# A change to a kernel

A Trainium2 kernel in raw Bass. Each change is traced through the code before it is run; then its result is given, and at the end why.

## The inputs

From the reference program:

~~~python
kernel_name = 'mk_metaformer_d2_conv_nchw256_r2_059149'
~~~

The reference program's inputs, by name, type and shape:

~~~text
x: float32 [16, 128, 32, 32]
L0_conv_router_w1: float32 [8, 128]
L0_conv_router_b1: float32 [8]
L0_conv_router_w2: float32 [4, 8]
L0_conv_router_b2: float32 [4]
L0_conv_expert_w: float32 [4, 128, 128, 3, 3]
L0_conv_expert_gn_gamma: float32 [4, 128]
L0_conv_expert_gn_beta: float32 [4, 128]
L0_conv_shared_w: float32 [128, 128]
L0_conv_shared_gn_gamma: float32 [128]
L0_conv_shared_gn_beta: float32 [128]
L0_ffn_router_w: float32 [8, 128]
L0_ffn_w1: float32 [8, 341, 128]
L0_ffn_w2: float32 [8, 128, 341]
L0_ffn_w3: float32 [8, 341, 128]
L1_conv_w1: float32 [128, 128]
L1_conv_b1: float32 [128]
L1_conv_w2: float32 [1152, 128]
L1_conv_b2: float32 [1152]
L1_ffn_gate_w: float32 [128, 8]
L1_ffn_gate_b: float32 [8]
L1_ffn_w1: float32 [8, 128, 512]
L1_ffn_b1: float32 [8, 512]
L1_ffn_w2: float32 [8, 512, 128]
L1_ffn_b2: float32 [8, 128]
~~~

## The kernel

This version passes the check below. Parts that the changes do not touch are left out, as marked.

~~~python
from contextlib import ExitStack
import numpy as np
import concourse.bass as bass
from concourse import mybir
F32 = mybir.dt.float32
F16 = mybir.dt.float16
BF16 = mybir.dt.bfloat16
I32 = mybir.dt.int32
ALU = mybir.AluOpType
ACT = mybir.ActivationFunctionType
AX_X = mybir.AxisListType.X
P = 128
IMAGES, C, H, W = 16, 128, 32, 32
PIX = H * W
# ... lines 15 to 17 left out
HP, WP = H + 2, W + 2
TAPS = 9
# ... lines 20 to 28 left out
ROW = 132
REG = TOKENS + TILE
SLOTS = E * REG + TILE
TILES0 = 2 * TOKENS // TILE + E
# ... lines 33 to 39 stand in the diff
NS = 7
class Img:
    def __init__(self, q, k, per=2):
        self.b = q * per + k
# ... lines 44 to 50 left out
def some(value):
    return not isinstance(value, int) or value > 0
def upto(value, last):
    return min(value, last) if isinstance(value, int) else value
def sweep(eng, n, step, line=None, count=0, per=2):
# ... lines 56 to 81 left out
    def step(self):
        self.n += 1
        return self.base + self.n
# ... lines 85 to 92 left out
def bcast(ap, n):
    return ap.unsqueeze(2).to_broadcast([ap.shape[0], ap.shape[1], n])
def build(nc, a, out):
    slots = nc.dram_tensor("slot_rows", (SLOTS, ROW), F32, kind="Internal").ap()
    back0 = nc.dram_tensor("ffn0_rows", (2 * TOKENS, C), F32, kind="Internal").ap()
    parked = nc.dram_tensor("conv1_weights", (P, (1 + TAPS) * P), F32, kind="Internal").ap()
    back1 = nc.dram_tensor("ffn1_rows", (TOKENS, C), F32, kind="Internal").ap()
    ctx = ExitStack()
    with ctx:
        def sb(name, shape, dt=F32):
            return ctx.enter_context(nc.sbuf_tensor(name, shape, dt))
# ... lines 104 to 106 left out
        def sem(name):
            if name not in sems:
                sems[name] = ctx.enter_context(nc.semaphore(name))
            return sems[name]
        tokens = sb("tokens", [P, NT, C])
        wa_h = sb("wa_h", [P, EC * TAPS * P], F16)
        wa_l = sb("wa_l", [P, EC * TAPS * P], F16)
        ws_h = sb("ws_h", [P, P], F16)
        ws_l = sb("ws_l", [P, P], F16)
        wb1_h = sb("wb1_h", [P, E * HID0P], F16)
        wb1_l = sb("wb1_l", [P, E * HID0P], F16)
        wb3_h = sb("wb3_h", [P, E * HID0P], F16)
        wb3_l = sb("wb3_l", [P, E * HID0P], F16)
        wb2_h = sb("wb2_h", [P, E * NJ0 * C], F16)
        wb2_l = sb("wb2_l", [P, E * NJ0 * C], F16)
        wd1_h = sb("wd1_h", [P, E * HID1], F16)
        wd1_l = sb("wd1_l", [P, E * HID1], F16)
# ... lines 124 to 130 stand in the diff
                n = -(-int(np.prod(shape)) * (2 if dt in (F16, BF16) else 4) // 4)
                ap = tensor[:, used[0]:used[0] + n]
                used[0] += n
                assert used[0] <= tensor.shape[1], (used[0], tensor.shape)
# ... lines 135 to 142 left out
        t = carve(small)
        ident = t([P])
# ... lines 145 to 155 left out
        b2_taps = t([TAPS])
# ... lines 157 to 159 left out
        fills = fill.to_broadcast([P, QT, ROW])
# ... lines 161 to 164 left out
        scale = t([2 * NS])
# ... lines 166 to 176 left out
        eidx = t([2, 2], I32)
# ... lines 178 to 193 left out
        mask = t([TPI, E], BF16)
        msum = t([E])
        msum16 = t([E], BF16)
# ... lines 197 to 203 stand in the diff
        ntm = tA([TPI, C])
        nT = ntm.rearrange("p t c -> p (t c)")
        rows = [tA([TPI, ROW]) for _ in range(2)]
# ... lines 207 to 210 left out
        pad_h = [tA([HP, WP], F16) for _ in range(2)]
        pad_l = [tA([HP, WP], F16) for _ in range(2)]
        act_o = [tA([PIX]) for _ in range(2)]
        acc = [tA([PIX]) for _ in range(2)]
        tC = carve(work)
# ... lines 216 to 223 stand in the diff
        xh = [tB([TILE], F16) for _ in range(2)]
        xl = [tB([TILE], F16) for _ in range(2)]
        sg = [tB([TILE]) for _ in range(2)]
        g32 = [tB([TILE]) for _ in range(4)]
        gh = [tB([NJ1, TILE], F16) for _ in range(2)]
        gl = [tB([NJ1, TILE], F16) for _ in range(2)]
# ... lines 230 to 242 left out
        finite = tF([PIX], I32)
# ... lines 244 to 246 left out
        nat_a = tN([EC, C * TAPS])
# ... lines 248 to 253 left out
        nat_c2 = tN([TAPS, P])
# ... lines 255 to 258 left out
        cw_stage = tD([(1 + TAPS) * P])
        cw = wa_h[:, 0:2 * (1 + TAPS) * P].bitcast(F32)
        VEC = dict(eg=0, eb=4, sg=8, sb=9, cb1=10, fb2=11, rw0=19, rw1=27, fb1=35, end=67)
        def vec(name, i=0, n=1):
            return vecs[:, VEC[name] + i:VEC[name] + i + n]
        psum = ctx.enter_context(nc.psum_tensor("banks", [P, 8, 512], F32))
        tp = psum[:, 0:2, :].rearrange("p a b -> p (a b)")
        tp_tok = tp.rearrange("p (t c) -> p t c", t=TPI)
        pair = [psum[:, 2:4, :].rearrange("p a b -> p (a b)"), psum[:, 4:6, :].rearrange("p a b -> p (a b)")]
        def of(j):
            return 0 if j == 2 else 1
        sm_a = psum[:, 6, :]
# ... lines 271 to 273 left out
        taps_of = nat_a.rearrange("p e (c k) -> p e k c", k=TAPS)
        blocks = [taps_of[:, e, k, :] for e in range(EC) for k in range(TAPS)]
# ... lines 276 to 292 left out
        def _(sp):
# ... lines 294 to 328 left out
            for i in range(TOKENS // TILE):
                sp.dma_start(back1[i * TILE:(i + 1) * TILE, :].rearrange("(q p) c -> p q c", p=P),
                             fill[:, :, 0:C].to_broadcast([P, QT, C])).then_inc(sem("zeroed"), 16)
# ... lines 332 to 405 left out
        def _(pool_e):
# ... lines 407 to 414 left out
            pool_e.memset(ident, 0.0).then_inc(sem("pool_steps"), 1)
# ... lines 416 to 453 left out
            def tile_step(p, i, n, dst, limit):
                if live(i, n):
# ... lines 456 to 460 left out
                    pool_e.tensor_copy(idg[i.v][:, :, 0:1].bitcast(I32), xt[i.u][:, :, C:C + 1]).then_inc(sem(p + "ids_copied"), 1)
                    pool_e.tensor_copy(idg[i.v][:, :, 1:2], xt[i.u][:, :, C + 1:C + 2]).then_inc(sem(p + "ids_copied"), 1)
                old = i + (-2)
                if live(old, n):
# ... lines 465 to 467 left out
                    for qq in range(QT):
                        pool_e.indirect_dma_start(
                            dst, bass.IndirectOffsetOnAxis(ap=idg[old.v][:, qq, 0:1].bitcast(I32), axis=0),
# ... lines 471 to 485 left out
            def c_step(i):
                nxt = i + 1
                if isinstance(i.b, int) and i.b == -1:
                    sum_rows(nxt)
                if live(i + 2, IMAGES):
# ... lines 491 to 505 stand in the diff
        def _(pe):
            pe.wait_ge(sem("pool_steps"), 6)
            pe.wait_ge(sem("const_ready"), 3)
            pe.wait_ge(sem("setup_loaded"), 16 * LOADS)
            pe.transpose(sm_a[:, 0:VEC["end"]], nat_v[0:VEC["end"], :], ident[0:VEC["end"], 0:VEC["end"]])
            pe.transpose(sm_a[0:8, 128:128 + EC], nat_r2[0:EC, :], ident[0:EC, 0:EC]).then_inc(sem("pe_turned"), 1)
            for g, (ins, _) in enumerate(plain):
                for j, x in enumerate(ins):
                    ins_ = pe.transpose(psum[:, g, j * P:(j + 1) * P], x, ident)
                ins_.then_inc(sem("plain_done"), 1)
            pe.wait_ge(sem("scale_steps"), 1)
            pe.transpose(sm_b[0:NS, 0:P], mx, ident).then_inc(sem("pe_turned"), 1)
            pe.wait_ge(sem("scale_steps"), 2)
            pe.matmul(sm_b[:, 128:128 + 2 * NS], ones_f[0:NS, :], spread[0:NS, :], start=True, stop=True).then_inc(sem("pe_turned"), 1)
            for g, (ins, _, _, _) in enumerate(groups):
# ... lines 521 to 524 left out
                for j, x in enumerate(ins):
                    ins_ = pe.transpose(psum[:, g % 6, j * P:(j + 1) * P], x, ident)
# ... lines 527 to 529 left out
            def turn(dst, blocks):
                for tt, x in enumerate(blocks):
                    last = pe.transpose(dst[:, tt * P:(tt + 1) * P], x, ident)
                return last
# ... lines 534 to 537 left out
            def route_turn(p, i):
                pe.wait_ge(sem(p + "rows_ready"), i.b + 1)
                turn(tp, [rows[row_buffer(p, i, 0)][:, tt, 0:C] for tt in range(TPI)]).then_inc(sem(p + "nT_done"), 1)
            def logits(p, i, w):
# ... lines 542 to 544 left out
                for tt in range(TPI):
                    last = pe.matmul(sm_b[:, tt * E:(tt + 1) * E], nT[:, tt * P:(tt + 1) * P], w, start=True, stop=True)
                last.then_inc(sem(p + "logits_done"), 1)
            def positions(p, i):
# ... lines 549 to 552 left out
                for tt in range(TPI - 1):
                    later = mask[:, tt:tt + 1, :].to_broadcast([P, TPI - 1 - tt, E])
                    pe.matmul(pos[:, (tt + 1) * E:].rearrange("p (t e) -> p t e", e=E), ones, later, start=False, stop=False)
                before = msum16.unsqueeze(1).to_broadcast([P, TPI, E])
                pe.matmul(pos.rearrange("p (t e) -> p t e", e=E), ones, before, start=False, stop=True).then_inc(sem(p + "pos_done"), 1)
            def group_mean(i, j):
# ... lines 559 to 561 left out
                elif j == 1:
                    pe.wait_ge(sem("A_h8"), upto(i.b + 2, IMAGES))
                elif j == 2:
                    pe.wait_ge(sem("A_gn_read0"), upto(i.b + 2, IMAGES))
                pe.matmul(sm_a[:, 0:2], group, me2[:, of(j), :], start=True, stop=True).then_inc(sem(f"A_gn_done{j}"), 1)
            def conv_half(i, j, half, regs, taps=range(TAPS)):
                dst = pair[of(j)][:, half * 512:(half + 1) * 512]
                h0 = half * (H // 2)
# ... lines 570 to 573 left out
                for k in taps:
                    dy, dx = k // 3, k % 3
                    rhs = [x[i.u][:, h0 + dy:h0 + dy + H // 2, dx:dx + W] for x in (pad_h, pad_l)]
                    ws = [x[:, bass.ds(e * (TAPS * P) + k * P, P)] for x in (wa_h, wa_l)]
                    last = three(dst, *ws, *rhs, k == 0, k == TAPS - 1)
                return last
            def a_step(i):
                older, old, nxt = i + (-2), i + (-1), i + 1
                regs = []
                if live(nxt, IMAGES):
# ... lines 584 to 586 left out
                    turn(tp, [xcm[nxt.u][:, tt * P:(tt + 1) * P] for tt in range(TPI)]).then_inc(sem("A_xt_done"), 1)
# ... lines 588 to 601 left out
                if live(old, IMAGES):
                    pe.wait_ge(sem("A_acc2"), old.b + 1)
                    pe.wait_ge(sem("A_ntm"), upto(old.b + 3, IMAGES))
                    turn(tp, [acc[old.u][:, tt * P:(tt + 1) * P] for tt in range(TPI)]).then_inc(sem("A_tok_done"), 1)
                if live(i, IMAGES):
                    conv_half(i, 1, 1, regs, range(5, TAPS)).then_inc(sem("A_conv_done1"), 1)
                if live(nxt, IMAGES):
# ... lines 609 to 611 left out
                    turn(tp, [ntm[:, tt, :] for tt in range(TPI)]).then_inc(sem("A_cm_done"), 1)
# ... lines 613 to 616 left out
                if live(nxt, IMAGES):
# ... lines 618 to 620 left out
                    pe.matmul(sm_a[0:8, 8:9], vec("rw1", 0, 8), pool[:, nxt.u, :], start=True, stop=True).then_inc(sem("A_r1_done"), 1)
# ... lines 622 to 625 left out
                if live(nxt, IMAGES):
# ... lines 627 to 629 left out
                    pe.matmul(sm_a[:, 16:16 + EC], hb[0:8, nxt.u, :], w2r[0:8, :], start=True, stop=True).then_inc(sem("A_r2_done"), 1)
# ... lines 631 to 633 left out
                if live(old, IMAGES):
                    pe.wait_ge(sem("A_padl_done"), upto(old.b + 3, IMAGES))
# ... lines 636 to 648 left out
                if live(i, IMAGES):
                    conv_half(i, 2, 1, regs, range(4, TAPS)).then_inc(sem("A_conv_done2"), 1)
            sweep(pe, IMAGES, a_step)
            def counts(p):
                pe.wait_ge(sem(p + "msum"), IMAGES)
                pe.matmul(sm_a[:, 32:32 + E], ones, msum16, start=True, stop=True).then_inc(sem(p + "counts_done"), 1)
            def ffn(p, n, nj, gated, w1, w3, w2):
# ... lines 656 to 658 left out
                def up(i, j, e):
# ... lines 660 to 665 left out
                    last = three(dst, *ws, xh[i.u], xl[i.u], True, True)
                    if gated:
                        ws = [x[:, bass.ds(e * (nj * P) + j * P, P)] for x in w3]
                        last = three(psum[:, 3 + 2 * m, :], *ws, xh[i.u], xl[i.u], True, True)
                    last.then_inc(sem(p + "up_done"), 1)
                def step(i):
                    nxt, old, older = i + 1, i + (-1), i + (-2)
                    if live(nxt, n):
                        pe.wait_ge(sem(f"{p}xt_loaded{nxt.u}"), nxt.h * 16 + 16)
                        if some(nxt.b - 1):
                            pe.wait_ge(sem(p + "xl_done"), nxt.b - 1)
                        turn(tbank[nxt.u], [xt[nxt.u][:, qq, 0:C] for qq in range(QT)]).then_inc(sem(p + "xt_done"), 1)
                    if live(i, n):
                        e = pe.value_load(tab_i[0:1, 1, bass.ds(i.b, 1)], min_val=0, max_val=E - 1)
                        pe.wait_ge(sem(p + "xl_done"), i.b + 1)
                        up(i, 0, e)
                    if live(older, n):
                        pe.wait_ge(sem(p + "y_copied"), older.b + 1)
                        if some(older.b):
                            pe.wait_ge(sem(p + "yt_ready"), older.b)
                        turn(ytbank, [ysb[:, qq * P:(qq + 1) * P] for qq in range(QT)]).then_inc(sem(p + "yt_done"), 1)
                    if live(i, n):
                        for j in range(1, nj):
                            up(i, j, e)
                    if live(old, n):
                        f = pe.value_load(tab_i[0:1, 1, bass.ds(old.b, 1)], min_val=0, max_val=E - 1)
                        pe.wait_ge(sem(p + "gl_done"), (old.b + 1) * nj)
                        if some(old.b):
                            pe.wait_ge(sem(p + "y_copied"), old.b)
                        for j in range(nj):
                            ws = [x[:, bass.ds(f * (nj * C) + j * C, C)] for x in w2]
                            last = three(ybank, *ws, gh[old.u][:, j, :], gl[old.u][:, j, :], j == 0, j == nj - 1)
                        last.then_inc(sem(p + "y_done"), 1)
                pe.wait_ge(sem(p + "table_ready"), 1)
                sweep(pe, n, step, per=4)
            counts("A_")
            ffn("B_", TILES0, NJ0, True, (wb1_h, wb1_l), (wb3_h, wb3_l), (wb2_h, wb2_l))
            def tap(i, k):
# ... lines 704 to 714 stand in the diff
                older, old, nxt = i + (-2), i + (-1), i + 1
                if live(i, IMAGES):
                    pe.wait_ge(sem("C_border_done"), i.b * 4 + 4)
                    if some(i.b - 1):
                        pe.wait_ge(sem("C_conv_copied"), i.b - 1)
                    tap(i, 0)
                if live(old, IMAGES):
                    pe.wait_ge(sem("C_conv_copied"), old.b + 1)
                    if some(old.b):
                        pe.wait_ge(sem("C_nT_copied"), old.b)
                    turn(tp, [cacc[:, tt * P:(tt + 1) * P] for tt in range(TPI)]).then_inc(sem("C_tok_done"), 1)
# ... lines 726 to 730 left out
                if live(nxt, IMAGES):
# ... lines 732 to 734 left out
                    turn(tp, [ntm[:, tt, :] for tt in range(TPI)]).then_inc(sem("C_cm_done"), 1)
# ... lines 736 to 738 left out
                if live(nxt, IMAGES):
                    pe.wait_ge(sem("C_inside"), nxt.b + 1)
                    if some(nxt.b):
                        pe.wait_ge(sem("C_wd_read"), nxt.b)
                    pe.matmul(sm_a[:, 0:1], cw[:, 0:P], pool[:, nxt.u, :], start=True, stop=True).then_inc(sem("C_h_done"), 1)
                if live(i, IMAGES):
                    tap(i, 6)
                if live(nxt, IMAGES):
                    pe.wait_ge(sem("C_gelu"), nxt.b + 1)
                    for k in range(TAPS):
# ... lines 749 to 755 stand in the diff
                if live(old, IMAGES):
                    logits("C_", old, gate1_w)
                if live(i, IMAGES):
# ... lines 759 to 763 left out
            def f_step(i):
                if live(i, IMAGES):
# ... lines 766 to 768 left out
                    turn(pair[i.u], [osum[i.u][:, tt * P:(tt + 1) * P] for tt in range(TPI)]).then_inc(sem("F_turned"), 1)
            sweep(pe, IMAGES, f_step)
        @block.scalar
        def _(act):
            act.wait_ge(sem("pe_turned"), 1)
            act.activation(vecs, sm_a[:, 0:VEC["end"]], ACT.Copy)
            act.activation(w2r[0:8, :], sm_a[0:8, 128:128 + EC], ACT.Copy).then_inc(sem("vecs_ready"), 1)
            for g, (ins, dst) in enumerate(plain):
                act.wait_ge(sem("plain_done"), g + 1)
                act.activation(dst, psum[:, g, 0:len(ins) * P], ACT.Copy).then_inc(sem("plain_copied"), 1)
            act.wait_ge(sem("scale_steps"), 3)
            for nat, s, hi in ((nat_d1.rearrange("p e f -> p (e f)"), D1, wd1_h), (nat_d2.rearrange("p e j c -> p (e j c)"), D2, wd2_h)):
                act.activation(hi[:, :], nat, ACT.Copy, scale=scale[:, NS + s:NS + s + 1]).then_inc(sem("direct_hi"), 1)
            for g, (ins, s, hi, _) in enumerate(groups):
                act.wait_ge(sem("group_done"), g + 1)
                act.activation(hi, psum[:, g % 6, 0:len(ins) * P], ACT.Copy, scale=scale[:, NS + s:NS + s + 1]).then_inc(sem("group_hi"), 1)
            def normalise(p, i, dst, src, s, what):
                for tt in range(TPI):
                    last = act.activation(dst(tt), src(tt), ACT.Identity, scale=s.rstd[:, tt:tt + 1], bias=s.bias[:, tt:tt + 1])
                last.then_inc(sem(p + what), 1)
# ... lines 789 to 798 left out
            def route_copy(p, i):
                act.wait_ge(sem(p + "nT_done"), i.b + 1)
                act.activation(nT, tp, ACT.Copy).then_inc(sem(p + "nT_copied"), 1)
# ... lines 802 to 804 left out
            def a_silu(i, j):
# ... lines 806 to 811 left out
                act.activation(act_o[par], pair[par], ACT.Silu, scale=gsb[:, par, 0:1], bias=gsb[:, par, 1:2]).then_inc(sem(f"A_silu{j}"), 1)
            def a_step(i):
# ... lines 814 to 821 left out
                if live(old, IMAGES):
# ... lines 823 to 825 left out
                    act.activation(dst, tp_tok, ACT.Copy).then_inc(sem("A_tok_copied"), 1)
# ... lines 827 to 834 left out
                if live(nxt, IMAGES):
                    act.wait_ge(sem("A_r1_done"), nxt.b + 1)
                    act.activation(h8[0:8, nxt.u, :], sm_a[0:8, 8:9], ACT.Silu, scale=1.0 / PIX, bias=b1r[0:8, :]).then_inc(sem("A_h8"), 1)
# ... lines 838 to 850 left out
                if live(old, IMAGES):
                    if some(old.b):
                        act.wait_ge(sem("A_scattered_rows1"), old.b * (16 * TPI))
                    act.activation(rows[1][:, :, 0:C], rows[0][:, :, 0:C], ACT.Copy).then_inc(sem("A_rows2_ready"), 1)
            sweep(act, IMAGES, a_step)
            def ffn(p, n, nj, gated, out_scale):
                nb = 2 if gated else 4
                def step(i):
                    nxt, old, older = i + 1, i + (-1), i + (-2)
                    if live(older, n):
                        act.wait_ge(sem(p + "y_done"), older.b + 1)
                        if some(older.b):
                            act.wait_ge(sem(p + "yt_done"), older.b)
                        if gated:
                            act.activation(ysb, psum[:, 6, :], ACT.Copy, scale=out_scale).then_inc(sem(p + "y_copied"), 1)
                        else:
                            apart(act)
                            f = act.value_load(tab_i[0:1, 1, bass.ds(older.b, 1)], min_val=0, max_val=E - 1)
                            act.activation(ysb, psum[:, 6, :], ACT.Identity, scale=out_scale,
                                           bias=vecs[:, bass.ds(f + VEC["fb2"], 1)]).then_inc(sem(p + "y_copied"), 1)
                    if live(nxt, n):
                        act.wait_ge(sem(p + "xt_done"), nxt.b + 1)
                        if some((nxt.b - 1) * nj):
                            act.wait_ge(sem(p + "up_done"), (nxt.b - 1) * nj)
                        act.activation(xh[nxt.u], psum[:, nxt.u, :], ACT.Copy).then_inc(sem(p + "xh_done"), 1)
                    if live(i, n):
                        if not gated:
                            e = act.value_load(tab_i[0:1, 1, bass.ds(i.b, 1)], min_val=0, max_val=E - 1)
                        for j in range(nj):
                            c = i.b * nj + j
                            m = (i.u * nj + j) % nb
                            act.wait_ge(sem(p + "up_done"), c + 1)
                            if gated:
                                if some(c - 1):
                                    act.wait_ge(sem(p + "g_done"), c - 1)
                                act.activation(sg[m], psum[:, 2 + 2 * m, :], ACT.Silu, scale=scale[:, S1:S1 + 1]).then_inc(sem(p + "silu"), 1)
                                if j:
                                    high(i, j - 1, c - 1)
                            else:
                                if some(c + 1 - nj):
                                    act.wait_ge(sem(p + "gl_done"), c + 1 - nj)
                                act.activation(g32[j], psum[:, 2 + m, :], ACT.Relu,
                                               bias=b1s[:, bass.ds(e * nj + j, 1)]).then_inc(sem(p + "up_read"), 1)
                        if gated:
                            high(i, nj - 1, i.b * nj + nj - 1)
                def high(i, j, c):
# ... lines 897 to 899 left out
                    act.activation(gh[i.u][:, j, :], g32[j], ACT.Copy).then_inc(sem(p + "gh_done"), 1)
                sweep(act, n, step, per=4)
            ffn("B_", TILES0, NJ0, True, y0_scale)
            def c_step(i):
                old, nxt = i + (-1), i + 1
                if live(nxt, IMAGES):
# ... lines 906 to 911 left out
                        act.wait_ge(sem("C_cm_done"), nxt.b)
                    apart(act)
                    tok = lambda tt: tokens[:, bass.ds(nxt.b * TPI + tt, 1), :].rearrange("p a c -> p (a c)")
                    normalise("C_", nxt, lambda tt: ntm[:, tt, :], tok, image_stats, "ntm")
# ... lines 916 to 922 stand in the diff
                if live(old, IMAGES):
                    route_rows("C_", old)
                    route_copy("C_", old)
                if live(i, IMAGES):
# ... lines 927 to 933 stand in the diff
            ffn("D_", TILES1, NJ1, False, y1_scale)
            def f_step(i):
                if live(i, IMAGES):
# ... lines 937 to 939 left out
                    act.activation(ocm[i.u], pair[i.u], ACT.Copy).then_inc(sem("F_out_ready"), 1)
            sweep(act, IMAGES, f_step)
        @block.vector
        def _(dve):
# ... lines 944 to 947 left out
            for col, x in ((SA, nat_a), (SS, nat_s), (S1, nat_b1), (S3, nat_b3), (S2, nat_b2), (D1, nat_d1), (D2, nat_d2)):
                x = x if len(x.shape) == 2 else x.rearrange("p a b -> p (a b)") if len(x.shape) == 3 else x.rearrange("p a b c -> p (a b c)")
                dve.tensor_reduce(mx[:, col:col + 1], x, AX_X, ALU.max, apply_absolute_value=True).then_inc(sem("dve_steps"), 1)
                dve.wait_ge(sem("dve_steps"), L.step())
            dve.tensor_reduce(gtmp[:, 0, :], vec("fb1", 0, 32), AX_X, ALU.max, apply_absolute_value=True).then_inc(sem("dve_steps"), 1)
            dve.wait_ge(sem("dve_steps"), L.step())
# ... lines 954 to 956 left out
            mi = m.bitcast(I32)
            sc, si = gmean[0:NS, 0, 0:1], gmean[0:NS, 0, 1:2]
            dve.reduce_max(m, sm_b[0:NS, 0:P], AX_X).then_inc(sem("dve_steps"), 1)
            dve.wait_ge(sem("dve_steps"), L.step())
            dve.tensor_scalar(m, m, 1e-30, None, ALU.max).then_inc(sem("dve_steps"), 1)
            dve.wait_ge(sem("dve_steps"), L.step())
            dve.tensor_scalar(mi, mi, 0x7F800000, None, ALU.bitwise_and).then_inc(sem("dve_steps"), 1)
            dve.wait_ge(sem("dve_steps"), L.step())
            dve.tensor_scalar(sc, m, 2.0, None, ALU.mult).then_inc(sem("dve_steps"), 1)
            dve.wait_ge(sem("dve_steps"), L.step())
            dve.tensor_scalar(si.bitcast(I32), sc.bitcast(I32), -1.0, float(0x7F000000), ALU.mult, ALU.add).then_inc(sem("dve_steps"), 1)
            dve.wait_ge(sem("dve_steps"), L.step())
            dve.tensor_scalar(spread[0:NS, 0:NS], ident[0:NS, 0:NS], sc, None, ALU.mult).then_inc(sem("dve_steps"), 1)
            dve.wait_ge(sem("dve_steps"), L.step())
            dve.tensor_scalar(spread[0:NS, NS:2 * NS], ident[0:NS, 0:NS], si, None, ALU.mult).then_inc(sem("scale_steps"), 1)
            dve.wait_ge(sem("pe_turned"), 3)
            dve.tensor_copy(scale, sm_b[:, 128:128 + 2 * NS]).then_inc(sem("scale_steps"), 1)
            dve.wait_ge(sem("scale_steps"), 3)
            def s_(c):
                return scale[:, c:c + 1]
            for n, c in enumerate((SA, SS)):
                dve.scalar_tensor_tensor(out=neg_sq[:, n:n + 1], in0=s_(c), scalar=-1.0, in1=s_(c), op0=ALU.mult, op1=ALU.mult).then_inc(sem("dve_steps"), 1)
                dve.wait_ge(sem("dve_steps"), L.step())
            dve.tensor_tensor(y0_scale, s_(S1), s_(S3), ALU.mult).then_inc(sem("dve_steps"), 1)
            dve.wait_ge(sem("dve_steps"), L.step())
            dve.tensor_tensor(y0_scale, y0_scale, s_(S2), ALU.mult).then_inc(sem("dve_steps"), 1)
            dve.wait_ge(sem("dve_steps"), L.step())
            dve.tensor_tensor(y1_scale, s_(D1), s_(D2), ALU.mult).then_inc(sem("dve_steps"), 1)
            dve.wait_ge(sem("dve_steps"), L.step())
            dve.tensor_scalar(gam[:, 0, 0:EC], vec("eg", 0, EC), s_(SA), None, ALU.mult).then_inc(sem("dve_steps"), 1)
            dve.wait_ge(sem("dve_steps"), L.step())
            dve.tensor_scalar(gam[:, 0, EC:EC + 1], vec("sg"), s_(SS), None, ALU.mult).then_inc(sem("dve_steps"), 1)
            dve.wait_ge(sem("dve_steps"), L.step())
            dve.tensor_copy(gam[:, 2, 0:EC], vec("eb", 0, EC))
            dve.tensor_copy(gam[:, 2, EC:EC + 1], vec("sb"))
            dve.tensor_scalar(gam[:, 1, :], gam[:, 0, :], -1.0, None, ALU.mult).then_inc(sem("dve_steps"), 1)
            dve.wait_ge(sem("dve_steps"), L.step())
            dve.tensor_scalar(b1s, vec("fb1", 0, E * NJ1), scale[:, NS + D1:NS + D1 + 1], None, ALU.mult).then_inc(sem("dve_steps"), 1)
            dve.wait_ge(sem("dve_steps"), L.step())
            dve.wait_ge(sem("const_ready"), 9)
            dve.tensor_scalar(first_slot, first_slot, 2.0, None, ALU.mult).then_inc(sem("dve_steps"), 1)
            dve.wait_ge(sem("dve_steps"), L.step())
            dve.memset(msum, 0.0).then_inc(sem("dve_steps"), 1)
            dve.wait_ge(sem("dve_steps"), L.step())
            dve.memset(msum16, 0.0).then_inc(sem("dve_steps"), 1)
            dve.wait_ge(sem("dve_steps"), L.step())
            dve.tensor_copy(idf, iota_t).then_inc(sem("dve_steps"), 1)
            dve.wait_ge(sem("dve_steps"), L.step())
            for n, (nat, s, hi, lo) in enumerate(((nat_d1.rearrange("p e f -> p (e f)"), D1, wd1_h, wd1_l),
                                                  (nat_d2.rearrange("p e j c -> p (e j c)"), D2, wd2_h, wd2_l))):
                dve.wait_ge(sem("direct_hi"), n + 1)
                dve.scalar_tensor_tensor(out=lo[:, :], in0=nat, scalar=scale[:, NS + s:NS + s + 1], in1=hi[:, :], op0=ALU.mult, op1=ALU.subtract).then_inc(sem("dve_steps"), 1)
                dve.wait_ge(sem("dve_steps"), L.step())
            for g, (ins, s, hi, lo) in enumerate(groups):
                dve.wait_ge(sem("group_hi"), g + 1)
                dve.scalar_tensor_tensor(out=lo, in0=psum[:, g % 6, 0:len(ins) * P], scalar=scale[:, NS + s:NS + s + 1],
                                         in1=hi, op0=ALU.mult, op1=ALU.subtract).then_inc(sem("group_split"), 1)
# ... lines 1014 to 1016 left out
            def rsqrt(r, v, tmp):
                dve.tensor_scalar(r.bitcast(I32), v.bitcast(I32), -0.5, MAGIC, ALU.mult, ALU.add).then_inc(sem("dve_steps"), 1)
                seen = L.step()
                yield
                dve.wait_ge(sem("dve_steps"), seen)
                for _ in range(3):
                    dve.scalar_tensor_tensor(out=tmp, in0=r, scalar=-0.5, in1=r, op0=ALU.mult, op1=ALU.mult).then_inc(sem("dve_steps"), 1)
                    seen = L.step()
                    yield
                    dve.wait_ge(sem("dve_steps"), seen)
                    dve.tensor_tensor(tmp, tmp, v, ALU.mult).then_inc(sem("dve_steps"), 1)
                    seen = L.step()
                    yield
                    dve.wait_ge(sem("dve_steps"), seen)
                    dve.scalar_tensor_tensor(out=r, in0=tmp, scalar=1.5, in1=r, op0=ALU.add, op1=ALU.mult).then_inc(sem("dve_steps"), 1)
                    seen = L.step()
                    yield
                    dve.wait_ge(sem("dve_steps"), seen)
            def rsqrt_column(r, v, half, tmp):
                dve.tensor_scalar(r.bitcast(I32), v.bitcast(I32), -0.5, MAGIC, ALU.mult, ALU.add)
                dve.tensor_scalar(half, v, -0.5, None, ALU.mult).then_inc(sem("dve_steps"), 1)
                seen = L.step()
                yield
                dve.wait_ge(sem("dve_steps"), seen)
                for _ in range(3):
                    dve.scalar_tensor_tensor(out=tmp, in0=r, scalar=half, in1=r, op0=ALU.mult, op1=ALU.mult).then_inc(sem("dve_steps"), 1)
                    seen = L.step()
                    yield
                    dve.wait_ge(sem("dve_steps"), seen)
                    dve.scalar_tensor_tensor(out=r, in0=tmp, scalar=1.5, in1=r, op0=ALU.add, op1=ALU.mult).then_inc(sem("dve_steps"), 1)
                    seen = L.step()
                    yield
                    dve.wait_ge(sem("dve_steps"), seen)
            def token_stats(x, eps, s, done):
                for tt in range(TPI):
                    last = dve.bn_stats(s.st[:, tt, :], x(tt))
                last.then_inc(sem("dve_steps"), 1)
                seen = L.step()
                yield
                dve.wait_ge(sem("dve_steps"), seen)
                apart(dve)
                for tt in range(TPI):
                    last = dve.bn_aggr(s.mv[:, tt, :], s.st[:, tt, :])
                last.then_inc(sem("dve_steps"), 1)
                seen = L.step()
                yield
                dve.wait_ge(sem("dve_steps"), seen)
                dve.tensor_scalar(s.var, s.mv[:, :, 1], eps, None, ALU.add).then_inc(sem("dve_steps"), 1)
                seen = L.step()
                yield
                dve.wait_ge(sem("dve_steps"), seen)
# ... lines 1068 to 1070 left out
            def top(view, width, desc, tmp, hot, best, first):
                dve.tensor_reduce(best, view, AX_X, ALU.max).then_inc(sem("dve_steps"), 1)
                seen = L.step()
                yield
                dve.wait_ge(sem("dve_steps"), seen)
                dve.tensor_tensor(tmp, view, bcast(best, width), ALU.is_equal).then_inc(sem("dve_steps"), 1)
                seen = L.step()
                yield
                dve.wait_ge(sem("dve_steps"), seen)
                dve.tensor_tensor(tmp, tmp, desc, ALU.mult).then_inc(sem("dve_steps"), 1)
                seen = L.step()
                yield
                dve.wait_ge(sem("dve_steps"), seen)
                dve.tensor_reduce(first, tmp, AX_X, ALU.max).then_inc(sem("dve_steps"), 1)
                seen = L.step()
                yield
                dve.wait_ge(sem("dve_steps"), seen)
                dve.tensor_tensor(hot, tmp, bcast(first, width), ALU.is_equal).then_inc(sem("dve_steps"), 1)
                seen = L.step()
                yield
                dve.wait_ge(sem("dve_steps"), seen)
# ... lines 1092 to 1105 left out
                    dve.tensor_tensor(shifted, lg, gate1_b.to_broadcast([P, TPI, E]), ALU.add).then_inc(sem("dve_steps"), 1)
                    seen = L.step()
                    yield
                    dve.wait_ge(sem("dve_steps"), seen)
                    lg = shifted
                dve.tensor_reduce(s8[0], lg, AX_X, ALU.max).then_inc(sem("dve_steps"), 1)
                seen = L.step()
                yield
                dve.wait_ge(sem("dve_steps"), seen)
# ... lines 1115 to 1117 left out
                dve.tensor_reduce(s8[1], exped, AX_X, ALU.add).then_inc(sem("dve_steps"), 1)
                seen = L.step()
                yield
                dve.wait_ge(sem("dve_steps"), seen)
                dve.reciprocal(s8[2], s8[1]).then_inc(sem("dve_steps"), 1)
                seen = L.step()
                yield
                dve.wait_ge(sem("dve_steps"), seen)
                dve.tensor_tensor(probs, exped, bcast(s8[2], E), ALU.mult).then_inc(sem("dve_steps"), 1)
                seen = L.step()
                yield
                dve.wait_ge(sem("dve_steps"), seen)
# ... lines 1130 to 1132 left out
                    dve.scalar_tensor_tensor(out=probs, in0=hots[:, 0], scalar=-2.0, in1=probs, op0=ALU.mult, op1=ALU.add).then_inc(sem("dve_steps"), 1)
                    seen = L.step()
                    yield
                    dve.wait_ge(sem("dve_steps"), seen)
# ... lines 1137 to 1149 left out
                    dve.tensor_tensor(s8[4], bests[:, 0, :], bests[:, 1, :], ALU.add).then_inc(sem("dve_steps"), 1)
                    seen = L.step()
                    yield
                    dve.wait_ge(sem("dve_steps"), seen)
                    dve.tensor_scalar(s8[4], s8[4], 1e-9, None, ALU.add).then_inc(sem("dve_steps"), 1)
                    seen = L.step()
                    yield
                    dve.wait_ge(sem("dve_steps"), seen)
                    dve.reciprocal(s8[5], s8[4]).then_inc(sem("dve_steps"), 1)
                    seen = L.step()
                    yield
                    dve.wait_ge(sem("dve_steps"), seen)
# ... lines 1162 to 1262 left out
            def a_gates(i):
# ... lines 1264 to 1293 left out
                dve.tensor_scalar(eidx[:, i.u, :], g_first, -1.0, float(EC), ALU.mult, ALU.add).then_inc(sem("A_gate_ready"), 1)
# ... lines 1295 to 1308 left out
                dve.tensor_tensor(g_pick, g_hot.unsqueeze(2).to_broadcast([P, 2, 3, EC]), tables, ALU.mult).then_inc(sem("dve_steps"), 1)
# ... lines 1310 to 1312 left out
                dve.tensor_reduce(sel[:, i.u], g_pick, AX_X, ALU.add).then_inc(sem("dve_steps"), 1)
# ... lines 1314 to 1324 left out
            def a_step(i):
# ... lines 1326 to 1340 left out
                if has_nxt:
                    dve.wait_ge(sem("A_padh_done"), nxt.b + 1)
                    inside = [x[nxt.u][:, 1:H + 1, 1:W + 1] for x in (pad_h, pad_l)]
                    dve.tensor_tensor(inside[1], tp.rearrange("p (h w) -> p h w", h=H), inside[0], ALU.subtract).then_inc(sem("A_padl_done"), 1)
# ... lines 1345 to 1352 left out
            def table(p, src, limit):
# ... lines 1354 to 1358 left out
                dve.tensor_scalar(cnt, sm_a[one, 32:32 + E], float(limit), None, ALU.min).then_inc(sem("dve_steps"), 1)
# ... lines 1360 to 1364 left out
                dve.tensor_tensor(thr, bcast(cnt, 33), iota_j[one].unsqueeze(1).to_broadcast([1, E, 33]), ALU.is_gt).then_inc(sem("dve_steps"), 1)
                dve.wait_ge(sem("dve_steps"), L.step())
                dve.tensor_reduce(til, thr, AX_X, ALU.add).then_inc(sem("dve_steps"), 1)
# ... lines 1368 to 1372 left out
                dve.tensor_tensor(big, bcast(iota_i[one], E), cum.unsqueeze(1).to_broadcast([1, TILES0, E]), ALU.is_ge).then_inc(sem("dve_steps"), 1)
                dve.wait_ge(sem("dve_steps"), L.step())
                dve.tensor_reduce(o1, big, AX_X, ALU.add).then_inc(sem("dve_steps"), 1)
                dve.wait_ge(sem("dve_steps"), L.step())
                dve.tensor_tensor(big, big, til.unsqueeze(1).to_broadcast([1, TILES0, E]), ALU.mult).then_inc(sem("dve_steps"), 1)
                dve.wait_ge(sem("dve_steps"), L.step())
                dve.tensor_reduce(o2, big, AX_X, ALU.add).then_inc(sem("dve_steps"), 1)
                dve.wait_ge(sem("dve_steps"), L.step())
                dve.tensor_tensor(o3, iota_i[one], o2, ALU.subtract).then_inc(sem("dve_steps"), 1)
                dve.wait_ge(sem("dve_steps"), L.step())
                dve.tensor_scalar(o3, o3, float(TILE), None, ALU.mult).then_inc(sem("dve_steps"), 1)
                dve.wait_ge(sem("dve_steps"), L.step())
                dve.scalar_tensor_tensor(out=o4, in0=o1, scalar=float(REG), in1=o3, op0=ALU.mult, op1=ALU.add).then_inc(sem("dve_steps"), 1)
                dve.wait_ge(sem("dve_steps"), L.step())
                dve.tensor_scalar(tab_i[one, 0, :], o4, float(E * REG), None, ALU.min).then_inc(sem("dve_steps"), 1)
                dve.wait_ge(sem("dve_steps"), L.step())
                dve.tensor_scalar(tab_i[one, 1, :], o1, float(E - 1), None, ALU.min).then_inc(sem(p + "table_ready"), 1)
            def ffn(p, n, nj, gated, count):
                def low(i, j):
# ... lines 1392 to 1394 left out
                    dve.tensor_tensor(gl[i.u][:, j, :], g32[j], gh[i.u][:, j, :], ALU.subtract).then_inc(sem(p + "gl_done"), 1)
                def step(i):
                    nxt, older = i + 1, i + (-2)
                    if live(nxt, n):
                        dve.wait_ge(sem(p + "xh_done"), nxt.b + 1)
                        dve.tensor_tensor(xl[nxt.u], psum[:, nxt.u, :], xh[nxt.u], ALU.subtract).then_inc(sem(p + "xl_done"), 1)
                    for j in range(nj):
                        if live(i, n):
                            c = i.b * nj + j
                            m = (i.u * nj + j) % 2
                            if gated:
                                dve.wait_ge(sem(p + "silu"), c + 1)
                                if some(c + 1 - nj):
                                    dve.wait_ge(sem(p + "gl_done"), c + 1 - nj)
                                dve.scalar_tensor_tensor(out=g32[j], in0=psum[:, 3 + 2 * m, :], scalar=scale[:, NS + S1:NS + S1 + 1],
                                                         in1=sg[m], op0=ALU.mult, op1=ALU.mult).then_inc(sem(p + "g_done"), 1)
                                if j:
                                    low(i, j - 1)
                            else:
                                dve.wait_ge(sem(p + "up_read"), c + 1)
                                if some(i.b - 1):
                                    dve.wait_ge(sem(p + "y_done"), i.b - 1)
                                dve.tensor_copy(gh[i.u][:, j, :], g32[j]).then_inc(sem("dve_steps"), 1)
                                dve.wait_ge(sem("dve_steps"), L.step())
                                low(i, j)
                        if j == 0 and live(older, n):
                            dve.wait_ge(sem(p + "yt_done"), older.b + 1)
                            dve.wait_ge(sem(p + "ids_copied"), older.b * 2 + 2)
                            last = older + (-2)
                            if live(last, n):
                                dve.wait_ge(sem(f"{p}scattered{last.v}"), (last.w + 1) * (16 * QT))
                            gate = idg[older.v][:, :, 1:2].to_broadcast([P, QT, C])
                            dve.tensor_tensor(yt[older.u], psum[:, 7, :].rearrange("p (q c) -> p q c", q=QT), gate, ALU.mult).then_inc(sem(p + "yt_ready"), 1)
                    if live(i, n) and gated:
                        low(i, nj - 1)
# ... lines 1430 to 1432 left out
            dve.memset(msum, 0.0).then_inc(sem("dve_steps"), 1)
            dve.wait_ge(sem("dve_steps"), L.step())
            dve.memset(msum16, 0.0).then_inc(sem("dve_steps"), 1)
# ... lines 1436 to 1446 stand in the diff
                dve.tensor_tensor(dst, dst, ya[i.u], ALU.add).then_inc(sem("C_added"), 1)
                dve.wait_ge(sem("C_added"), i.b + 1)
                apart(dve)
# ... lines 1450 to 1453 left out
                weave(token_stats(tok, 1e-6, image_stats, sem("C_image_stats")))
            def c_step(i):
                older, old, nxt = i + (-2), i + (-1), i + 1
# ... lines 1457 to 1462 stand in the diff
                    dve.tensor_tensor(dst, dst, tp_tok, ALU.add).then_inc(sem("C_tok_added"), 1)
# ... lines 1464 to 1472 stand in the diff
                    add_and_stats(i + 2)
                weave(has_old and route_choose("C_", old, 1, 0))
                weave(has_old and route_second("C_", old, 1))
                if has_nxt:
                    diagonals(nxt, 2)
            sweep(dve, IMAGES, c_step, L, STEPS_C)
            table("D_", "C_", CAP)
            ffn("D_", TILES1, NJ1, False, 4 * NJ1)
            def f_step(i):
# ... lines 1482 to 1491 left out
                dve.tensor_tensor(rep, rep, nn, ALU.subtract).then_inc(sem("dve_steps"), 1)
# ... lines 1493 to 1507 left out
def kernel(**inputs):
# ... lines 1509 to 1516 left out
    out = nc.dram_tensor("out_image", (IMAGES, C, H, W), F32, kind="ExternalOutput").ap()
# ... lines 1518 to 1520 left out
~~~

## The check

Each version is built for the chip and then run in the instruction-level simulator with its race detector on. The run must end, and the outputs must be finite and agree with the reference within bounds. A version can fail by a data race, a semaphore race, a deadlock, NaN or inf, wrong values, a read of memory that it has not written, or a refusal by the build. The simulator fills memory that was never written with NaN and refuses most reads of bytes that still belong to an earlier tile.

## Change 1, to the kernel above

~~~diff
--- before.py
+++ after.py
@@ -33,7 +33,7 @@
 TILES1 = TOKENS // TILE + E
 FILL_ID = 65536.0
 FLT_MAX = 3.4028234663852886e38
-STEPS_A, STEPS_C = 212, 90
+STEPS_A, STEPS_C = 212, 100
 GN_GROUP = 16
 MAGIC = float(0x5F3759DF)
 SA, SS, S1, S3, S2, D1, D2 = range(7)
@@ -124,7 +124,7 @@
         wd2_h = sb("wd2_h", [P, E * NJ1 * C], F16)
         wd2_l = sb("wd2_l", [P, E * NJ1 * C], F16)
         work = sb("work", [P, 11800])
-        small = sb("small", [P, 2800])
+        small = sb("small", [P, 2824])
         def carve(tensor):
             used = [0]
             def take(shape, dt=F32):
@@ -197,7 +197,10 @@
         idf = t([TPI])
         slot_i = t([2, TPI], I32)
         hg = t([1])
-        wd = t([TAPS])
+        wd = t([TAPS + 1])
+        wd_exp, wd_down = t([1]), t([1])
+        wd_up = t([2, 1])
+        wd_hl = t([2, TAPS], F16)
         tab_i = t([2, TILES0], I32)
         tail_i = t([E], I32)
         tA = carve(work)
@@ -216,8 +219,9 @@
         tC([shared_end])
         ya = [tC([TPI, C]) for _ in range(2)]
         yb = [tC([TPI, C]) for _ in range(2)]
-        vpad = [tC([HP, WP]) for _ in range(2)]
-        diag = tC([TAPS, P])
+        vpad = [tC([2, HP, WP], F16) for _ in range(2)]
+        diag = tC([2, TAPS, P], F16)
+        ident16 = tC([P], F16)
         cacc = tC([PIX])
         tB = carve(work)
         xt = [tB([QT, ROW]) for _ in range(2)]
@@ -491,15 +495,15 @@
                     sum_rows(i + 2)
                 scatters("C_", i + (-2), 1)
                 if live(nxt, IMAGES):
-                    pool_e.wait_ge(sem("C_inside"), nxt.b + 1)
+                    pool_e.wait_ge(sem("C_low"), nxt.b + 1)
                     apart(pool_e)
                     v = vpad[nxt.u]
-                    pool_e.tensor_copy(v[:, 0:1, 1:W + 1], v[:, 2:3, 1:W + 1]).then_inc(sem("C_border_done"), 1)
-                    pool_e.tensor_copy(v[:, H + 1:H + 2, 1:W + 1], v[:, H - 1:H, 1:W + 1]).then_inc(sem("C_border_done"), 1)
+                    pool_e.tensor_copy(v[:, :, 0, 1:W + 1], v[:, :, 2, 1:W + 1]).then_inc(sem("C_border_done"), 1)
+                    pool_e.tensor_copy(v[:, :, H + 1, 1:W + 1], v[:, :, H - 1, 1:W + 1]).then_inc(sem("C_border_done"), 1)
                     pool_e.wait_ge(sem("C_border_done"), nxt.b * 4 + 2)
                     apart(pool_e)
-                    pool_e.tensor_copy(v[:, :, 0:1], v[:, :, 2:3]).then_inc(sem("C_border_done"), 1)
-                    pool_e.tensor_copy(v[:, :, W + 1:W + 2], v[:, :, W - 1:W]).then_inc(sem("C_border_done"), 1)
+                    pool_e.tensor_copy(v[:, :, :, 0], v[:, :, :, 2]).then_inc(sem("C_border_done"), 1)
+                    pool_e.tensor_copy(v[:, :, :, W + 1], v[:, :, :, W - 1]).then_inc(sem("C_border_done"), 1)
             sweep(pool_e, IMAGES, c_step)
             sweep(pool_e, TILES1, lambda i: tile_step("D_", i, TILES1, back1, TOKENS), per=4)
         @block.tensor
@@ -704,11 +708,12 @@
                 if k % 3 == 0:
                     pe.wait_ge(sem("C_diag"), i.b * 3 + k // 3 + 1)
                 dy, dx = k // 3, k % 3
-                for half in range(2):
-                    h0 = half * (H // 2)
-                    last = pe.matmul(pair[i.u][:, half * 512:(half + 1) * 512], diag[:, k, :],
-                                     vpad[i.u][:, h0 + dy:h0 + dy + H // 2, dx:dx + W],
-                                     start=(k == 0), stop=(k == TAPS - 1))
+                for w, v in ((0, 0), (0, 1), (1, 0)):
+                    for half in range(2):
+                        h0 = half * (H // 2)
+                        last = pe.matmul(pair[i.u][:, half * 512:(half + 1) * 512], diag[:, w, k, :],
+                                         vpad[i.u][:, v, h0 + dy:h0 + dy + H // 2, dx:dx + W],
+                                         start=(k == 0 and w + v == 0), stop=(k == TAPS - 1 and w == 1))
                 if k % 3 == 2:
                     last.then_inc(sem("C_taps_done"), 1)
             def c_step(i):
@@ -749,7 +754,7 @@
                         last = pe.matmul(sm_a[:, 8 + k:9 + k], cw[:, (1 + k) * P:(2 + k) * P], hg, start=True, stop=True)
                     last.then_inc(sem("C_wd_done"), 1)
                 if live(old, IMAGES):
-                    pe.wait_ge(sem("C_inside"), upto(old.b + 3, IMAGES))
+                    pe.wait_ge(sem("C_low"), upto(old.b + 3, IMAGES))
                     route_turn("C_", old)
                 if live(i, IMAGES):
                     tap(i, 7)
@@ -916,7 +921,7 @@
                     act.wait_ge(sem("C_cm_done"), nxt.b + 1)
                     if some(nxt.b * 3 - 3):
                         act.wait_ge(sem("C_taps_done"), nxt.b * 3 - 3)
-                    act.activation(vpad[nxt.u][:, 1:H + 1, 1:W + 1], tp.rearrange("p (h w) -> p h w", h=H), ACT.Copy,
+                    act.activation(vpad[nxt.u][:, 0, 1:H + 1, 1:W + 1], tp.rearrange("p (h w) -> p h w", h=H), ACT.Copy,
                                    accum_out=pool[:, nxt.u, :]).then_inc(sem("C_inside"), 1)
                     act.wait_ge(sem("C_h_done"), nxt.b + 1)
                     act.activation(hg, sm_a[:, 0:1], ACT.Gelu, scale=1.0 / PIX, bias=vec("cb1")).then_inc(sem("C_gelu"), 1)
@@ -927,7 +932,7 @@
                     act.wait_ge(sem("C_taps_done"), i.b * 3 + 3)
                     if some(i.b):
                         act.wait_ge(sem("C_tok_done"), i.b)
-                    act.activation(cacc, pair[i.u], ACT.Copy).then_inc(sem("C_conv_copied"), 1)
+                    act.activation(cacc, pair[i.u], ACT.Copy, scale=wd_up[:, i.u, :]).then_inc(sem("C_conv_copied"), 1)
                 if live(old, IMAGES):
                     route_exp("C_", old)
             sweep(act, IMAGES, c_step)
@@ -1436,11 +1441,32 @@
             dve.wait_ge(sem("dve_steps"), L.step())
             dve.tensor_copy(idf, iota_t).then_inc(sem("dve_steps"), 1)
             dve.wait_ge(sem("dve_steps"), L.step())
+            dve.memset(wd[:, TAPS:TAPS + 1], 1e-30).then_inc(sem("dve_steps"), 1)
+            dve.wait_ge(sem("dve_steps"), L.step())
+            def split_taps(i):
+                def step():
+                    dve.wait_ge(sem("dve_steps"), L.step())
+                down, up = wd_down, wd_up[:, i.u, :]
+                dve.tensor_reduce(wd_exp, wd, AX_X, ALU.max, apply_absolute_value=True).then_inc(sem("dve_steps"), 1)
+                step()
+                dve.tensor_scalar(wd_exp.bitcast(I32), wd_exp.bitcast(I32), 0x7F800000, None, ALU.bitwise_and).then_inc(sem("dve_steps"), 1)
+                step()
+                dve.tensor_scalar(down.bitcast(I32), wd_exp.bitcast(I32), -1.0, float(0x7E800000), ALU.mult, ALU.add).then_inc(sem("dve_steps"), 1)
+                step()
+                if some(i.b - 1):
+                    dve.wait_ge(sem("C_conv_copied"), i.b - 1)
+                dve.tensor_scalar(up, wd_exp, 2.0, None, ALU.mult).then_inc(sem("C_up"), 1)
+                dve.tensor_scalar(wd_hl[:, 0, :], wd[:, 0:TAPS], down, None, ALU.mult).then_inc(sem("dve_steps"), 1)
+                step()
+                dve.scalar_tensor_tensor(out=wd_hl[:, 1, :], in0=wd[:, 0:TAPS], scalar=down, in1=wd_hl[:, 0, :],
+                                         op0=ALU.mult, op1=ALU.subtract).then_inc(sem("dve_steps"), 1)
+                step()
             def diagonals(i, third):
                 if some(i.b * 3 - 2 + third):
                     dve.wait_ge(sem("C_taps_done"), i.b * 3 - 2 + third)
                 k = slice(3 * third, 3 * third + 3)
-                dve.tensor_tensor(diag[:, k, :], ident.unsqueeze(1).to_broadcast([P, 3, P]), bcast(wd[:, k], P), ALU.mult).then_inc(sem("C_diag"), 1)
+                eye = ident16.unsqueeze(1).unsqueeze(1).to_broadcast([P, 2, 3, P])
+                dve.tensor_tensor(diag[:, :, k, :], eye, wd_hl[:, :, k].unsqueeze(3).to_broadcast([P, 2, 3, P]), ALU.mult).then_inc(sem("C_diag"), 1)
             def add_and_stats(i):
                 dve.wait_ge(sem("C_y_summed"), i.b + 1)
                 dst = tokens[:, bass.ds(i.b * TPI, TPI), :]
@@ -1457,6 +1483,8 @@
                 has_older, has_old, has_nxt = (live(x, IMAGES) for x in (older, old, nxt))
                 if isinstance(i.b, int) and i.b == -1:
                     add_and_stats(nxt)
+                    dve.tensor_copy(ident16, ident).then_inc(sem("dve_steps"), 1)
+                    dve.wait_ge(sem("dve_steps"), L.step())
                 if has_old:
                     dve.wait_ge(sem("C_tok_done"), old.b + 1)
                     dst = tokens[:, bass.ds(old.b * TPI, TPI), :]
@@ -1464,9 +1492,13 @@
                 weave(has_old and route_stats("C_", old),
                       has_older and route_place("C_", older, 1))
                 if has_nxt:
+                    dve.wait_ge(sem("C_inside"), nxt.b + 1)
+                    v = vpad[nxt.u][:, :, 1:H + 1, 1:W + 1]
+                    dve.tensor_tensor(v[:, 1], tp.rearrange("p (h w) -> p h w", h=H), v[:, 0], ALU.subtract).then_inc(sem("C_low"), 1)
                     dve.wait_ge(sem("C_wd_done"), nxt.b + 1)
-                    dve.tensor_tensor(wd, sm_a[:, 8:8 + TAPS], b2_taps, ALU.add).then_inc(sem("C_wd_read"), 1)
+                    dve.tensor_tensor(wd[:, 0:TAPS], sm_a[:, 8:8 + TAPS], b2_taps, ALU.add).then_inc(sem("C_wd_read"), 1)
                     dve.wait_ge(sem("C_wd_read"), nxt.b + 1)
+                    split_taps(nxt)
                     diagonals(nxt, 0)
                     diagonals(nxt, 1)
                 if live(i + 2, IMAGES):
~~~

### Trace

1. Hunks in order.
- `STEPS_C` goes from 90 to 100.
- `small` goes from 2800 to 2824 words.
- `wd` grows to 10 columns. New in `small`: `wd_exp`, `wd_down`, `wd_up` [2,1], `wd_hl` [2,9] F16.
- `vpad` becomes [2,34,34] F16, `diag` [2,9,128] F16, and `ident16` is new in `work`.
- Pool: the border copies wait on `C_low` and cover both halves.
- PE: `tap` issues three products per half, and `route_turn` is gated by `C_low`.
- ACT: the interior is written to `vpad[..., 0]`, and `cacc` is scaled by `wd_up`.
- DVE: memset of `wd[:, 9]`, `split_taps`, a new `diagonals`, the `ident16` copy, and a `tp` minus high step that increments `C_low`.

2. Space in `small`. The new words are 1 + 1 + 1 + 2 + 9 = 14, with `wd_hl` at 18·2/4 = 9. The allowance grew by 24, so the carve holds. SBUF grows 96 bytes per partition; the full total cannot be formed.

3. Space in `work`. Each `vpad` is 2·1156·2/4 = 1156 words as before. `diag` is 2304·2/4 = 1152, as before. `ident16` adds 64. After `shared_end` come 2048 + 2048 + 2312 + 1152 + 64 + 1024 = 8648. The printed shared part is `ntm` 1024 plus `rows` 2·8·132 = 2112, so 3136, taking TPI as 8 (1024 pixels over 128). The sum is 11784 of 11800. Lines 207 to 210 are left out, so `shared_end` itself is not shown; on printed lines 16 words remain.

4. Does `ident16` overwrite live phase B data? It sits near words 10696 to 10760, perhaps over late B buffers. The copy follows `add_and_stats(nxt)`, which opens with `dve.wait_ge(sem("C_y_summed"), i.b + 1)`. Those sums read rows that phase B scattered. The gather's own waits are left out, but `ya` shares the same `work` bytes and needs that order too. Its one reader, `diagonals`, is on DVE after `dve.wait_ge(sem("dve_steps"), L.step())`.

5. Arithmetic of `split_taps`. `wd[:, 9]` is set to 1e-30 and waited for, so the maximum is positive. Masking leaves 2^(e-127). `0x7E800000` is 253<<23, so `down` is 2^(126-e) and `up` is 2^(e-126): exact inverses. Both integer operands are multiples of 2^23, exact in the fp32 ALU. Scaled taps lie below 1, safe in fp16.

6. Same-engine hazards. VectorE needs a wait or an explicit drain for read-after-write, and the Trainium skill's vector page says the automatic DRAIN after each op alone is not enough. Each read of `wd_exp`, `down` and `wd_hl[:, 0]` follows a `step()`; the second write of `wd_hl` is waited for before `diagonals`. `wd` is covered by `C_wd_read`. Only `up` signals `C_up`, which nobody waits on. Does ACT read `wd_up` too early? ACT waits `C_taps_done` at 3i+3, PE's taps wait `C_diag`, and the diagonals come later than `up` on VectorE, whose queue is strict FIFO and which drains each operation before the next starts. The waited `wd_hl` writes also lie between.

7. Reuse of `wd_up`. For image 2, slot 0, DVE waits `C_conv_copied >= 1`, which is image 0's copy. For image 15 the wait is 14, image 13's copy. Images 0 and 1 need none. `some` omits exactly those.

8. Count of steps. `split_taps` takes five `L.step()` calls: reduce, mask, down, high, low. The allowance rises by ten. The one-time `ident16` step falls in trip -1, which lacks the `old` and `older` work. How `sweep` counts the steps of a pass is in left-out lines.

9. Data flow of `vpad`. ACT writes half 0 after `C_taps_done >= 3·nxt - 3`, so image nxt-2 has been consumed. DVE writes half 1 after `C_inside`. Pool copies rows 0 and 33 after `C_low`, then columns 0 and 33 of all 34 rows after `C_border_done >= 4n+2`. All 2·34·34 elements are written before `tap`, which waits 4n+4. Shapes [P,2,32] and [P,2,34] match on both sides.

10. New reader of `tp`. Could PE overwrite banks 0 and 1 while DVE still subtracts? In trip 0, `tap(0, 0)` waits `C_border_done >= 4`, hence Pool's wait on `C_low >= 1`, and only then comes the turn of image 1. In trip 1, `tap(1, 0)` implies `C_low >= 2` before `C_tok_done`'s turn. `route_turn` waits old+3 = nxt+1; in trip 14 that is 16, so trip 15 and trip 16 find it already met. ACT's next work after the interior reads `sm_a`, bank 6. ACT reaches `tp` again only through `nT_done`, behind that `route_turn`.

11. Deadlock. DVE's `C_inside` wait precedes `C_wd_done`, which already depended on it through `C_h_done` and `C_gelu`. PE's new dependence at `route_turn` is on DVE's subtraction, which follows `route_stats(old)` and `route_place(older)`. Does the latter need a PE product issued after `route_turn`? The call of `positions` is left out. Phase A has the same shape: `A_padl_done` at old+3, produced on DVE and waited on by PE. No printed line closes a cycle. The `C_conv_copied` wait needs ACT's previous trip only.

12. `tap`. For each half the first product (0,0) at k = 0 has start, and all later ones accumulate; stop comes at k = 8, w = 1. The halves are separate banks, so the clearing of one does not touch the other. Nine taps times three products give hi·hi + hi·lo + lo·hi, with an error near 2^-22. `last` is the final (1,0) product of half 1, so `C_taps_done` covers all reads of that third of `diag`. `diagonals` waits 3n-2+third, which is the previous image's same third.

13. Operand rules. `[P,2,3,P]` has three free dims, as in the existing `g_pick` instruction. The subtraction takes one PSUM input and one SBUF input. The accumulator output sums fp32 results before the fp16 write, so the pooled mean keeps its precision. ACT's `scale` is a [P,1] column, per channel, matching the output partitions of `cacc`. Pool touches SBUF only.

14. Weighing. The riskiest new access is DVE's read of `tp`; `pe.wait_ge(sem("C_low"), upto(old.b + 3, IMAGES))` and the chain from `C_border_done` close it. What remains open is unseen: `shared_end`, the exactness of `STEPS_C`, and where `positions` is issued. No printed line yields a fault, so a pass is the forecast.

Verdict before the run: it passes the check (chance of passing: 82 in 100).

### Result

The version passed the check. It also gave the right result on a Trainium2 chip.

## Why change 1 passed

A near version failed with a data race:

~~~text
RaceCondition: Single-core race (core 0)
READ(work) without proper synchronization with prior op WRITE(work) which is DVE instruction #3378, but this READ is only synchronized with DVE instructions through #3374. The current op is SDMA packets on SWDGE queue 0 (qPoolDynamic) engines 0,1,2,3,4,5,6,7,8,9,10,11,12,13,14,15 (#543 on engine 0).
Prior Instruction I-13502 : DVE TensorCopy wait:S[dve_steps]>=1743 out=[dt.float16@work_set+21392:[[23600, 128], [1, 128]]] in=[dt.float32@small_set:[[2824, 128], [1, 128]]]  update:S[dve_steps]++1
[cut]
~~~

From that version to this one:

~~~diff
--- before.py
+++ after.py
@@ -1442,6 +1442,4 @@
             dve.tensor_copy(idf, iota_t).then_inc(sem("dve_steps"), 1)
             dve.wait_ge(sem("dve_steps"), L.step())
-            dve.tensor_copy(ident16, ident).then_inc(sem("dve_steps"), 1)
-            dve.wait_ge(sem("dve_steps"), L.step())
             dve.memset(wd[:, TAPS:TAPS + 1], 1e-30).then_inc(sem("dve_steps"), 1)
             dve.wait_ge(sem("dve_steps"), L.step())
@@ -1486,4 +1484,6 @@
                 if isinstance(i.b, int) and i.b == -1:
                     add_and_stats(nxt)
+                    dve.tensor_copy(ident16, ident).then_inc(sem("dve_steps"), 1)
+                    dve.wait_ge(sem("dve_steps"), L.step())
                 if has_old:
                     dve.wait_ge(sem("C_tok_done"), old.b + 1)
~~~

The place closest to breaking was the new `ident16`, which lies in `work` over phase B's buffers. This version copies it after `add_and_stats(nxt)`, whose first line is `dve.wait_ge(sem("C_y_summed"), i.b + 1)`. For image 0 that holds DVE until Pool has summed rows that phase B scattered. Pool's waits inside `sum_rows` are left out; the pass shows that the order suffices for the simulator, and the version also ran right on the chip.

The near version copied straight after `dve.tensor_copy(idf, iota_t)`, behind only a `dve_steps` wait, which orders DVE with itself. Its message names that copy: a float16 write at `work_set+21392`, which is word 10696, the start of `ident16`. The unsynchronised read comes from a SWDGE DMA on `qPoolDynamic`, ordered with DVE only through #3374, while the copy is #3378. The reader is likely a late phase B scatter from `yt`; the message does not name the buffer.

The deciding rule comes from the message and code: an engine may write reused bytes only after the DMA that reads them is known to be done, and the writer's own counter does not show that.

The trace in hindsight. Step 4 decided it: it put `ident16` at "10696 to 10760" and closed the reuse with `C_y_summed`.

False words:
- Step 4, "shares the same `work` bytes": `ya` spans words 3136 to 5184.
- Step 6, "drains each operation before the next starts": the Trainium skill's vector page says a next op that is not held starts earlier.
- Step 10, "only through `nT_done`": the next trip's `vpad` activation reads `tp` behind `C_cm_done`.

Step 14 ranked the `tp` read riskiest; the near run broke at `ident16`.

Steps 3, 4, 8 and 11 rested on left-out lines (`shared_end`, `sum_rows`, `sweep`, `positions`). The message's offset confirms 3136 words for `shared_end`; the pass settles the step count and cycle for this build.

To carry over. When a change puts a new constant into a scratch buffer that phases share, check that its first write follows a wait that proves the earlier phase's DMA reads are done, not only a wait on the writing engine's own counter.
